# A change to a kernel

A Trainium2 kernel in raw Bass. Each change is traced through the code before it is run; then its result is given, and at the end why.

## The inputs

From the reference program:

~~~python
kernel_name = 'mk_adaln_d2_jaxref_r8_752cd1'
~~~

The reference program's inputs, by name, type and shape:

~~~text
L0_attn_x: float32 [4, 256, 256]
L0_attn_Wq: float32 [256, 2048]
L0_attn_Wk: float32 [256, 2048]
L0_attn_Wv: float32 [256, 2048]
L0_attn_Wz: float32 [256, 2048]
L0_attn_Wa: float32 [256, 16]
L0_attn_Wb: float32 [256, 16]
L0_attn_conv_q_w: float32 [2048, 4]
L0_attn_conv_k_w: float32 [2048, 4]
L0_attn_conv_v_w: float32 [2048, 4]
L0_attn_norm_w: float32 [2048]
L0_attn_Wout: float32 [2048, 256]
L0_ffn_lut: float32 [16]
L0_ffn_gate_idx: int32 [688, 256]
L0_ffn_up_idx: int32 [688, 256]
L0_ffn_down_idx: int32 [256, 688]
L0_c: float32 [4, 256]
L0_wmod: float32 [256, 1536]
L1_attn_wq_codes: float32 [256, 2048]
L1_attn_wq_scales: float32 [8, 2048]
L1_attn_bq: float32 [2048]
L1_attn_wk_codes: float32 [256, 2048]
L1_attn_wk_scales: float32 [8, 2048]
L1_attn_bk: float32 [2048]
L1_attn_wv_codes: float32 [256, 2048]
L1_attn_wv_scales: float32 [8, 2048]
L1_attn_bv: float32 [2048]
L1_attn_wo_codes: float32 [2048, 256]
L1_attn_wo_scales: float32 [64, 256]
L1_attn_bo: float32 [256]
L1_ffn_norm_w: float32 [256]
L1_ffn_gate_w: float32 [32, 256]
L1_ffn_w13: float32 [32, 256, 256]
L1_ffn_w2: float32 [32, 128, 256]
L1_ffn_shared_gate_w: float32 [256, 128]
L1_ffn_shared_up_w: float32 [256, 128]
L1_ffn_shared_down_w: float32 [128, 256]
L1_c: float32 [4, 256]
L1_wmod: float32 [256, 1536]
~~~

## The kernel

This version passes the check below. Parts that the changes do not touch are left out, as marked.

~~~python
from contextlib import ExitStack
import concourse.bass as bass
from concourse import mybir
ALU = mybir.AluOpType
ACT = mybir.ActivationFunctionType
AX = mybir.AxisListType
F32 = mybir.dt.float32
F32R = mybir.dt.float32r
I32 = mybir.dt.int32
U32 = mybir.dt.uint32
P = 128
B, S, D = 4, 256, 256
T = B * S
KC = D // P
NT = T // P
HN = NT // 2
H, HD, TAPS = 16, 128, 4
# ... lines 18 to 29 left out
E, TOPK, CAP = 32, 4, 256
NE = E + 1
ROW = D + E
# ... lines 33 to 37 left out
EW = 3 * D
# ... lines 39 to 44 left out
C_ID, C_ONE, C_INV, C_STRICT, C_MASK, C_SEAM, C_COS, C_SIN, C_IOTA, C_TOK = 0, 128, 256, 384, 512, 640, 643, 899, 1155, 1187
# ... lines 46 to 49 left out
REUSED = {"moe_T": "a0_q", "moe_x_hi": "a0_k", "moe_x_lo": "a0_v", "moe_ahead": "a0_w_hi", "moe_w_hi": "a0_ssq", "moe_w_lo": "a0_ssq_s", "moe_up_0": "a0_z", "moe_up_1": "a0_S", "moe_act": "a0_A",
          "moe_silu": "a0_o", "moe_eo_0": "a0_g", "moe_eo_1": "a0_gT", "moe_down": "a0_vT", "moe_xt": "a0_v_tok",
          "moe_sh_up": "a0_rc_k", "moe_mask": "a0_rc_q", "moe_count": "a0_rqk", "moe_sum": "a0_tap_k", "moe_xt_ps": "a0_gT_sb",
# ... lines 53 to 57 left out
def build(nc, a, out, b_rows, code_rows):
    ctx = ExitStack()
    slot_rows = nc.dram_tensor("slot_rows", (SLOTS, ROW), F32, kind="Internal").ap()
    out_rows = nc.dram_tensor("out_rows", (T * TOPK, D), F32, kind="Internal").ap()
# ... lines 62 to 64 left out
    def sg(name):
        name = REUSED.get(name, name)
        if name not in named:
            named[name] = ctx.enter_context(nc.semaphore(name))
        return named[name]
    def norm(tag, step, k=KC - 1):
        order = [t for t in ("n0a", "n0b", "r0", "n1a", "n1b", "n2a", "n2b", "n3a", "n4a", "n3b", "n4b")
                 if t not in {"mean": "r0 n4a n4b", "centred": "r0 n4a n4b", "scaled": "r0 n4a n4b", "out": "r0 n4a n4b", "sq": "r0",
                              "var": "r0", "std": "n0a n0b r0 n1a n1b n2a n2b"}.get(step, "").split()]
# ... lines 74 to 76 left out
    def at(name, n):
        return sg(name), n + (H if name in REUSED else 0)
# ... lines 79 to 89 left out
    def rows_back(j, n):
        return loaded_last(f"moe_xb{2 * j + n}" if j < TOPK - 1 else f"moe_w{n}")
# ... lines 92 to 99 left out
    with ctx:
        psum = ctx.enter_context(nc.psum_tensor("psum", [P, 8 * 512], F32))[:, :]
        def bank(i, n=512):
            return psum[:, i * 512:i * 512 + n]
        x_t, h_t = sb("x_t", KC * T), sb("h_t", KC * T)
        cst, par_in = sb("cst", C_ALL), sb("par_in", M_ALL)
        G, halves, lut_w_r = twice("G", H * T, H * T + LUTC)
# ... lines 107 to 109 left out
        ident, ones, inv_d = cst[:, C_ID:C_ID + P], cst[:, C_ONE:C_ONE + P], cst[:, C_INV:C_INV + P]
# ... lines 111 to 121 left out
        mod = [few(6 * KC * B), few(6 * KC * B)]
        msgn, mabs = few(6 * KC * B), few(6 * KC * B)
        stat, rstd, neg_half = few(NT), few(NT), few(2 * NT)
        ct = [few(KC * B), few(KC * B)]
# ... lines 126 to 129 left out
        ga_bo = few(KC * B)
# ... lines 131 to 136 left out
        UPPER = 3 * (B * (S + PAD)) + 9 * T + TAPS + 3 * BAND
# ... lines 138 to 149 left out
        UW = B * (S + PAD)
# ... lines 151 to 170 left out
        v_last, sgb, fc, fsq, fb = sqq, [sqq[:, 0:512], sqq[:, 512:1024]], sqk, ze, A[:, 0:T]
# ... lines 172 to 187 left out
        (wo_c,) = carve(H * D, base=15 * T + 4 * QKV + 4 * QK)
        wo_s = G[:, 12 * T:12 * T + H * D]
# ... lines 190 to 201 left out
        w4, place = carve(NT * TOPK, 2 * E, base=at_x)
        e_halves = carve(*[2 * CAP] * 4, *[2 * D] * 4, base=at_x + NT * TOPK + 2 * E, of=arena_r)
        x_h, x_l, w_h, w_l = e_halves[0:2], e_halves[2:4], e_halves[4:6], e_halves[6:8]
        names = ("eq", "prod", "lg", "ex", "mk", "rank", "val", "far", "m8", "mi", "mif", "slot_f", "slot_i", "mx", "sm", "less", "nth")
        routes = carve(*[TOPK * HN * E, TOPK * HN * E, *[HN * E] * 6, HN * 8, HN * 8, HN * 8, HN * TOPK, HN * TOPK, HN, HN, HN * TOPK * TOPK, HN * TOPK] * 2,
# ... lines 207 to 216 left out
        sgs, aas, y0, _, o4 = carve_g(EW, T, T, KC * T, NT * ROW, NT * TOPK * D)
# ... lines 218 to 226 left out
        (diag3,) = carve_g(EW, T)
# ... lines 228 to 236 left out
        def by_batch(v):
            return v.rearrange("p (b s) -> p b s", b=B)
# ... lines 239 to 246 left out
        def modv(l, w, k, b):
            c = (w * KC + k) * B + b
# ... lines 249 to 265 left out
        def part_var_pe(pe, tag, sq, at_bank=5):
            for t in range(HN):
                for k in range(KC):
                    pe.wait_ge(*norm(tag, "sq", k))
                    i = nc.tensor.matmul(bank(at_bank)[:, t:t + P], part(sq, k)[:, t * P:t * P + P], inv_d,
                                         start=(k == 0), stop=(k == KC - 1), skip_group_check=True)
# ... lines 272 to 275 left out
        def part_square_act(act, tag, c, sq):
            for k in range(KC):
                act.wait_ge(*norm(tag, "centred", k))
                nc.scalar.activation(part(sq, k), part(c, k), ACT.Square).then_inc(norm(tag, "sq")[0], 1)
        def part_centre_dve(dve, tag, n, c, at_bank=4):
            dve.wait_ge(*norm(tag, "mean"))
            for k in range(KC):
                nc.vector.tensor_tensor(part(c, k), half(x_t, k, n), bank(at_bank), ALU.subtract).then_inc(norm(tag, "centred")[0], 1)
        def part_stat_dve(dve, tag, n, at_bank=5):
            dve.wait_ge(*norm(tag, "var"))
            nc.vector.tensor_scalar(stat[:, n * HN:(n + 1) * HN], bank(at_bank)[:, 0:HN], 1.0, 1e-5, ALU.mult, ALU.add)\
                .then_inc(norm(tag, "stat")[0], 1)
# ... lines 288 to 291 left out
        def part_diag_dve(dve, tag, n, d):
            dve.wait_ge(*norm(tag, "rstd"))
            nc.vector.tensor_tensor(by_tile(d[:, 0:512]), over_tiles(ident, HN), over_cols(rstd[:, n * HN:(n + 1) * HN], P), ALU.mult)\
# ... lines 295 to 318 left out
        def half_var_pe(pe, tag, n, at_bank):
            for t in range(HN):
                for k in range(KC):
                    pe.wait_ge(*norm(tag, "sq", k))
                    c = k * T + (n * HN + t) * P
                    i = nc.tensor.matmul(bank(at_bank)[:, t:t + P], ln_sq[:, c:c + P], inv_d,
                                         start=(k == 0), stop=(k == KC - 1), skip_group_check=True)
# ... lines 326 to 340 left out
        def half_diag_dve(dve, tag, n, r):
            nc.vector.tensor_tensor(by_tile(half(ln_b, 0, n)), over_tiles(ident, HN), over_cols(r[:, n * HN:(n + 1) * HN], P), ALU.mult)\
# ... lines 343 to 386 left out
        def turns0(eng, turn):
            turn(0, 0, 0, (1, 4), 0)
            turn(1, 0, 1, (1, 2, 4), 0)
            with eng.Fori(0, (H - 4) // 4) as i:
# ... lines 391 to 399 left out
        def turns1(eng, turn):
            turn(1, 0, 1, (1, 2))
            with eng.Fori(1, H // 2) as i:
# ... lines 403 to 412 left out
        def _(sp):
# ... lines 414 to 434 left out
            def diagonals(par):
                return bass.AP(tensor=bands.tensor, offset=par * P * BAND, ap=[[BAND + 1, P], [WIDE, NT], [1, TAPS]])
            def scatter(h, par):
                c = bass.ds(h * NT * TAPS, NT * TAPS)
                sp.dma_start(diagonals(par), by_tile(gates[:, c], TAPS)).then_inc(sg(f"a0_lags{par}"), 16)
            def turn(h, hh, par, ahead):
# ... lines 441 to 456 left out
                sp.dma_start(out_rows.rearrange("(h p r) c -> h p r c", h=H, p=P)[h],
                             nil.unsqueeze(1).broadcast_to([P, T * TOPK // (H * P), D])).then_inc(sg("moe_fill"), 16)
# ... lines 459 to 468 left out
            with sp.Fori(1, H // 2 - 1) as i:
# ... lines 470 to 472 left out
            turn(H - 1, H // 2 - 1, 1, False)
            sp.wait_ge(sg("a0_z"), H)
            sp.dma_start(lut_idx[:, 0:LPRE], a["idx_pre"]).then_inc(sg("in_idx"), 16)
            sp.dma_start(wout[:, 0:H * D // 2], a["w_out"][:, 0:H * D // 2]).then_inc(again("in_wout_a")[0], 16)
            sp.dma_start(lut_idx[:, LPRE:LUTC - LPOST].rearrange("p (h c) -> p h c", c=LW),
                         a["idx"].rearrange("h p c -> p h c")).then_inc(again("in_idx_b")[0], 16)
            sp.dma_start(wout[:, H * D // 2:H * D], a["w_out"][:, H * D // 2:H * D]).then_inc(sg("in_wout_b"), 16)
            sp.dma_start(lut_idx[:, LUTC - LPOST:LUTC], a["idx_post"]).then_inc(again("in_idx_c")[0], 16)
            sp.wait_ge(sg("a0_sq_rows"), 16 * H)
            sp.dma_start(sq_in, sq_rows).then_inc(again("in_sq")[0], 16)
            def load1(h):
                sp.dma_start(code, a["qkv_codes"][h]).then_inc(sg("a1_code"), 16)
                for g in range(4):
                    sp.dma_start(scl[32 * g:32 * g + 32, :], a["qkv_scales"][h][g:g + 1, :].broadcast_to([32, QKV]))\
                        .then_inc(sg("a1_code"), 16)
            sp.wait_ge(sg("attn_out"), 2 * KC)
# ... lines 489 to 500 stand in the diff
            for e in range(WRING):
                sp.dma_start(we[e], a["w_moe"][e]).then_inc(sg(f"moe_w{e}"), 16)
            sp.dma_start(wsh, a["w_moe"][E]).then_inc(sg("moe_wsh"), 16)
            sp.wait_ge(sg("attn_out"), 4 * KC)
            for e in range(WRING, WRING + AHEAD):
                sp.dma_start(we_of(e), a["w_moe"][e]).then_inc(sg("moe_ahead"), 16)
            def load_rows(e):
                sp.dma_start(xb[e % RING].rearrange("p (r c) -> p r c", c=ROW),
                             slot_rows[e * CAP:(e + 1) * CAP, :].rearrange("(r p) c -> p r c", p=P))\
                    .then_inc(sg(f"moe_xb{e % RING}"), 16)
            sp.wait_ge(*at("moe_in", 16 * NT * TOPK))
            sp.wait_ge(*at("moe_wov_ps", 1))
            for e in range(RING):
                load_rows(e)
            def load_choice(j, parts=2):
                for wait in scattered(E - TOPK + j):
                    sp.wait_ge(*wait)
                for n in range(parts):
                    c = slice(n * NT // parts, (n + 1) * NT // parts)
                    sp.dma_start(o4.rearrange("p (t j c) -> p t j c", t=NT, j=TOPK)[:, c, j],
                                 out_rows.rearrange("(t p j) c -> p t j c", t=NT, j=TOPK)[:, c, j]).then_inc(rows_back(j, n)[0], 16)
# ... lines 522 to 542 left out
            load_choice(3, B)
            for b in range(B):
# ... lines 545 to 547 left out
            sp.wait_ge(sg("out_written"), 16 * B)
        @block.tensor
        def _(pe):
            def modulation(l, at_bank, ws):
                for f in range(ws[0] * KC, (ws[-1] + 1) * KC):
                    for k in range(KC):
                        i = nc.tensor.matmul(bank(at_bank)[:, f * B:f * B + B],
                                             wmod[l][:, k * 6 * D + f * P:k * 6 * D + f * P + P],
                                             ct[l][:, k * B:k * B + B], start=(k == 0), stop=(k == KC - 1))
# ... lines 557 to 571 left out
            def by_halves(dst, w_h, w_l, x_h, x_l, start, stop):
                nc.tensor.matmul(dst, w_l, x_h, start=start, stop=False, skip_group_check=True)
                nc.tensor.matmul(dst, w_h, x_l, start=False, stop=False, skip_group_check=True)
                return nc.tensor.matmul(dst, w_h, x_h, start=False, stop=stop, skip_group_check=True)
# ... lines 576 to 583 left out
            def turn_ba():
                pe.wait_ge(sg("ba_sb"), 2)
                for s in range(TAPS):
                    for t in range(NT):
                        i = nc.tensor.transpose(lag_block(s)[:, t * 2 * H:t * 2 * H + 2 * H], ba_sb[:, t * P + s:t * P + s + P],
                                                ident[0:2 * H, 0:2 * H])
# ... lines 590 to 612 left out
            def turn(h, hh, par, st, zq):
                def project0(dst, j, n):
                    return halves0(dst, par, j, n)
                def squared_sums(j, s):
                    for i in range(NT):
                        n = j * NT + i
                        m = nc.tensor.matmul(bank(7)[:, n:n + P], sqr[s][:, i * P:i * P + P], ones,
                                             start=True, stop=True, skip_group_check=True)
# ... lines 621 to 637 left out
                if 3 in st:
                    pe.wait_ge(sg("a0_g"), h - 1)
                    for i in range(NT):
                        t = nc.tensor.transpose(g_block(i), sz[1 - zq][par][:, i * P:i * P + P], ident)
# ... lines 642 to 659 left out
                if 2 in st:
                    pe.wait_ge(sg("a0_conv_v"), 3 * h)
                    pe.wait_ge(sg("a0_silu_v"), evens(h))
                    for i in range(NT):
                        t = nc.tensor.transpose(slot(0)[:, i * P:i * P + P], cv[1 - par][:, i * P:i * P + P], ident)
# ... lines 665 to 687 left out
                if 2 in st:
# ... lines 689 to 692 left out
                    for i in range(NT):
                        nc.tensor.matmul(slot(1)[:, i * P:i * P + P], A[:, i * WIDE:i * WIDE + P], v_at[:, i * P:i * P + P],
                                         start=(i % 4 == 0), stop=(i % 2 == 0), skip_group_check=True)
                    for i in range(1, NT, 2):
                        c = (i - 1) * WIDE + P
                        m = nc.tensor.matmul(slot(1)[0:PAD, i * P:i * P + P], A[:, c:c + PAD], v_at[:, (i - 1) * P:i * P],
                                             start=False, stop=True, skip_group_check=True)
# ... lines 700 to 718 left out
            part_var_pe(pe, "n1a", fsq)
# ... lines 720 to 758 left out
            half_mean_pe(pe, "n1b", 1, 1)
            gate_up(0, 2)
            gate_up(0, 3)
            part_var_pe(pe, "n1b", fsq)
# ... lines 763 to 765 left out
            pe.wait_ge(*norm("n1b", "stat"))
            modulation(1, 5, range(6))
            part_spread_pe(pe, "n1b", fb)
            pe.wait_ge(sg("lut_done"), LCH)
            down(0)
            pe.wait_ge(*norm("n1b", "out"))
# ... lines 772 to 794 left out
            def turn1(h, hh, par, st):
# ... lines 796 to 807 left out
                def turned(b):
# ... lines 809 to 811 left out
                    for i in range(2):
                        for j in range(2):
                            t = nc.tensor.transpose(bank(6 + b % 2)[:, j * S + i * P:j * S + i * P + P],
                                                    prob[b % 2][:, i * S + j * P:i * S + j * P + P], ident)
# ... lines 816 to 844 left out
                if 2 in st:
                    pe.wait_ge(sg("a1_lo"), 3 * h + 2 if 1 in st else 3 * h)
                    pe.wait_ge(sg("a1_pt_lo"), 4 * h)
                    for b in range(B):
                        for j in range(2):
                            c, t = slice((2 * b + j) * P, (2 * b + j + 1) * P), slice(b * 512 + j * S, b * 512 + j * S + S)
                            m = by_halves(slot(1)[:, b * S:b * S + S], v_h[old][:, c], v_l[old][:, c], pt_h[:, t], pt_l[:, t],
                                          j == 0, j == 1)
                    m.then_inc(sg("a1_o"), 1)
            pe.wait_ge(sg("in_lo"), 3 * KC)
            pe.wait_ge(sg("a1_w_lo"), 1)
            project_by_halves(slot(0), 0, 0, (0,))
            half_mean_pe(pe, "n2b", 1, 3)
            project_by_halves(slot(1), 0, 1, (0,))
            part_var_pe(pe, "n2b", gsq)
            v_tiles(slot(3), 0, range(0, HN))
            part_spread_pe(pe, "n2b", gb)
            pe.wait_ge(sg("in_lo"), 4 * KC)
            project_by_halves(slot(0), 0, 0, (1,)).then_inc(sg("a1_q"), 1)
# ... lines 864 to 870 stand in the diff
                pe.wait_ge(*norm(tag, "out"))
                for t in range(HN):
                    for k in range(KC):
                        c = k * T + (n * HN + t) * P
                        i = nc.tensor.matmul(bank(6 + n)[:, t * E:t * E + E], h_t[:, c:c + P], gate_rms[:, k * E:k * E + E],
                                             start=(k == 0), stop=(k == KC - 1))
                i.then_inc(sg("moe_logits"), 1)
            def turned_rows(n):
                pe.wait_ge(sg("xr"), KC * (n + 1))
                for t in range(HN):
                    for k in range(KC):
                        c = k * T + (n * HN + t) * P
                        i = nc.tensor.transpose(bank(n + 2 * (t // 2))[:, (t % 2) * D + k * P:(t % 2) * D + k * P + P],
                                                xr[:, c:c + P], ident)
                    if t % 2:
                        i.then_inc(sg("moe_xt_ps"), 1)
            def counts_before():
                pe.wait_ge(*at("moe_mask", 1))
                for t in range(HN):
                    nc.tensor.matmul(count_at(1).rearrange("p (t e) -> p t e", e=E), ones,
                                     over_tiles(route[0]["mk"][:, t * E:t * E + E], HN),
                                     start=(t == 0), stop=False, skip_group_check=True)
            def counts(n):
                pe.wait_ge(*at("moe_mask", n + 1))
                for s in range(HN):
                    i = nc.tensor.matmul(count_at(n)[:, s * E:HN * E], ones if s else strict, route[n]["mk"][:, 0:(HN - s) * E],
                                         start=(n == 0 and s == 0), stop=(s == HN - 1), skip_group_check=True)
# ... lines 898 to 919 left out
            for n in range(2):
                for m in range(KC):
                    for h in range(H):
                        i = nc.tensor.matmul(bank(2 * m + n), wo_c[:, h * D + m * P:h * D + m * P + P],
# ... lines 924 to 943 left out
            for t in range(NT):
                i = nc.tensor.transpose(psum[0:E, 6 * 512 + t * P:6 * 512 + t * P + P],
                                        route[t // HN]["far"][:, (t % HN) * E:(t % HN) * E + E], ident)
            i.then_inc(sg("moe_wov_ps"), 1)
            def turn_rows(e):
# ... lines 949 to 951 left out
                for k in range(KC):
                    for r in range(2):
                        i = nc.tensor.transpose(bank(e % 2)[:, k * CAP + r * P:k * CAP + r * P + P],
                                                xb[e % RING][:, r * ROW + k * P:r * ROW + k * P + P], ident)
# ... lines 956 to 973 left out
                                         we_of(e)[:, 2 * D:EW], start=True, stop=True)
                i.then_inc(sg("moe_down"), 1)
            pe.wait_ge(*at("moe_y0", 2 * KC))
            pe.wait_ge(*at("moe_wov_sb", 1))
            turn_rows(0)
            turn_rows(1)
            up_e(0)
            for e in range(E):
                if e + 2 < E:
                    turn_rows(e + 2)
                if e + 1 < E:
                    up_e(e + 1)
                down_e(e)
            for r in range(2):
                pe.wait_ge(*at(f"moe_over{r}", 16 * (E // 2)))
            pe.wait_ge(*at("moe_diag", 1))
            for b in range(B):
# ... lines 991 to 1009 stand in the diff
            for l in range(2):
                nc.scalar.activation(ct[l], ct[l], ACT.Silu).then_inc(sg("silu_c"), 1)
            part_square_act(act, "n0a", n0_c[0], n0_sq[0])
            part_square_act(act, "n0b", n0_c[1], n0_sq[1])
            def copy_ba():
                act.wait_ge(sg("ba_ps"), 1)
                nc.scalar.activation(ba_sb[:, 0:T], psum[0:2 * H, 4 * 512:4 * 512 + T], ACT.Copy).then_inc(sg("ba_sb"), 1)
            def tanh_gates():
                act.wait_ge(sg("a_sb"), 5)
                nc.scalar.activation(gates, gates, ACT.Tanh).then_inc(sg("gate_tanh"), 1)
            def upper0(h, hh, par):
                act.wait_ge(sg(f"a0_w{par}"), 16 * (hh + 1))
                if since(h, 2):
                    act.wait_ge(sg("a0_v"), h - 1)
                nc.scalar.activation(w_hi[par], wh[par][:, 0:QKV], ACT.Copy).then_inc(sg("a0_w_hi"), 1)
            def silu_and_tap(h, w, s, dst):
# ... lines 1026 to 1038 left out
                nc.scalar.activation(by_batch(dst), by_batch(u[s])[:, :, 0:S], ACT.Copy,
                                     scale=par_in[:, bass.ds(M_CW + (w * H + h) * TAPS, 1)]).then_inc(sg("a0_tap_" + s), 1)
            def lut_act(c):
                o, n = lut_cols(c)
                act.wait_ge(sg("lut_b0"), c + 1)
                if c >= 2:
                    act.wait_ge(sg("lut_done"), c - 1)
                for p in range(1, PAIRS):
                    i = nc.scalar.activation(lut_v[c % 2][:, (p - 1) * LC:(p - 1) * LC + n], lut_b0[c % 2][:, 0:n], ACT.Identity,
                                             bias=lut[:, 2 * p:2 * p + 1], scale=lut_step[:, p:p + 1])
                i.then_inc(sg("lut_v"), 1)
                act.wait_ge(sg("lut_bits"), c + 1)
                nc.scalar.activation(lut_w[:, o:o + n], lut_b0[c % 2][:, 0:n], ACT.Identity, bias=lut[:, 0:1],
                                     scale=lut_step[:, 0:1]).then_inc(sg("lut_v0"), 1)
            def turn(h, hh, par, st, zq):
                if 3 in st:
                    act.wait_ge(sg("a0_o"), h - 1)
                    act.wait_ge(sg("a0_rqk"), h - 1)
                    for i in range(NT):
                        m = nc.scalar.activation(G[:, bass.ds((h - 2) * T + i * P, P)], slot(1)[:, i * P:i * P + P], ACT.Copy,
# ... lines 1059 to 1065 left out
                    nc.scalar.activation(v_tok, G[:, bass.ds(h * T - KC * T, T)], ACT.Square).then_inc(sg("a0_sqo"), 1)
# ... lines 1067 to 1075 left out
                if is_last(h, H + 1):
                    lut_act(2)
                if 3 in st:
                    act.wait_ge(sg("a0_gT"), h - 1)
                    act.wait_ge(sg("a0_sqo"), h - 1)
                    nc.scalar.activation(G[:, bass.ds((h - 2) * T, T)], psum[:, 4 * 512:4 * 512 + T], ACT.Copy,
                                         scale=par_in[:, bass.ds(M_NW + h - 2, 1)]).then_inc(sg("a0_gT_sb"), 1)
# ... lines 1083 to 1100 left out
                if is_last(h):
                    lut_act(0)
# ... lines 1103 to 1112 left out
                if is_last(h):
                    lut_act(1)
# ... lines 1115 to 1127 left out
            lut_act(3)
            lut_act(4)
            act.wait_ge(*norm("r0", "spread"))
            nc.scalar.activation(rb, psum[:, 4 * 512:4 * 512 + T], ACT.Copy).then_inc(sg("rms_sb"), 1)
            lut_act(5)
            lut_act(6)
            part_square_act(act, "n1a", fc, fsq)
            lut_act(7)
            lut_act(8)
            lut_act(9)
            def upper_x(n):
                for k in range(KC):
                    act.wait_ge(*norm(("n1a", "n1b")[n], "out", k))
                    nc.scalar.activation(part(xf[n][0], k), half(h_t, k, n), ACT.Copy).then_inc(sg("f_x_hi"), 1)
            def upper_gate_up(m):
                act.wait_ge(sg("lut_done"), -(-2 * UPC // LC))
                act.wait_ge(sg("a0_sq_rows"), 16 * H)
                nc.scalar.activation(up_tile(wg_h, m), up_tile(lut_w, m), ACT.Copy).then_inc(sg("f_w_hi"), 1)
            def upper_down():
                act.wait_ge(sg("lut_done"), LCH)
                act.wait_ge(sg("attn_out"), 2 * KC)
                for j in range(2):
                    nc.scalar.activation(down_part(wd_h, j), down_part(lut_w[:, 2 * UPC:LUTC], j), ACT.Copy).then_inc(sg("f_w_hi"), 1)
            def upper_h(n, m):
                r = min(P, INTER - m * P)
# ... lines 1153 to 1158 stand in the diff
                act.wait_ge(sg("f_g"), s + 1)
                if s >= 2:
                    act.wait_ge(sg("f_h"), s - 1)
                nc.scalar.activation(sgb[s % 2][0:r, :], ffn_bank(n, m, 0)[0:r, :], ACT.Silu).then_inc(sg("f_silu"), 1)
            def upper_in(n):
                for k in range(KC):
                    act.wait_ge(*norm(("n2a", "n2b")[n], "out", k))
                    nc.scalar.activation(half(g_h, k, n), half(h_t, k, n), ACT.Copy).then_inc(sg("in_hi"), 1)
# ... lines 1167 to 1188 stand in the diff
            upper_h(0, 5)
            upper_gate_up(0)
            upper_gate_up(1)
            upper_x(1)
            silu_f(1, 0)
            silu_f(1, 1)
            upper_h(1, 0)
            silu_f(1, 2)
            upper_h(1, 1)
            part_square_act(act, "n2a", gc, gsq)
            for m in range(3, MT):
# ... lines 1200 to 1207 stand in the diff
                old = 1 - par
                def expo(b):
                    n = 4 * (h - 1) + b
                    act.wait_ge(sg("a1_nmax"), n + 1)
                    if b >= 2:
                        act.wait_ge(sg("a1_T"), n - 1)
                    elif since(h, 2):
                        act.wait_ge(sg("a1_T"), n - 1)
                    for i in range(2):
                        e = nc.scalar.activation(prob[b % 2][:, i * S:i * S + S], bank(4 + b % 2)[:, i * S:i * S + S], ACT.Exp,
                                                 bias=nmax[:, 2 * b + i:2 * b + i + 1], scale=SCALE,
                                                 accum_out=rsum[:, 2 * b + i:2 * b + i + 1])
                    e.then_inc(sg("a1_exp"), 1)
                def pt_upper(b):
                    act.wait_ge(sg("a1_T"), 4 * (h - 1) + b + 1)
                    nc.scalar.activation(pt_h[:, b * 512:b * 512 + 512], bank(6 + b % 2), ACT.Copy).then_inc(sg("a1_pt_hi"), 1)
                if 1 in st and since(h, 1):
# ... lines 1225 to 1228 left out
                if 1 in st:
                    act.wait_ge(sg("a1_q"), h + 1)
                    nc.scalar.activation(q_h[par], slot(0), ACT.Identity, bias=par_in[:, bass.ds(M_BQKV + h, 1)])\
# ... lines 1232 to 1237 left out
                if 1 in st:
                    act.wait_ge(sg("a1_k"), h + 1)
                    nc.scalar.activation(k_h, slot(1), ACT.Identity, bias=par_in[:, bass.ds(M_BQKV + H + h, 1)])\
# ... lines 1241 to 1311 left out
            for t in range(NT):
                o = t * TOPK * D
                act.wait_ge(*rows_back(0, t // HN))
                nc.scalar.activation(o4[:, o:o + D], o4[:, o:o + D], ACT.Copy, scale=w4[:, t * TOPK:t * TOPK + 1])\
                    .then_inc(sg("moe_scaled"), 1)
        @block.vector
        def _(dve):
            def modulation(l, at_bank, ws, ps, base):
                n = KC * B
# ... lines 1321 to 1355 left out
            part_centre_dve(dve, "n0a", 0, n0_c[0], 4)
            dve.wait_ge(sg("in_x1"), 16)
            part_centre_dve(dve, "n0b", 1, n0_c[1], 6)
            part_stat_dve(dve, "n0a", 0, 5)
            lower0(0, 0)
            part_diag_dve(dve, "n0a", 0, n0_d[0])
            part_stat_dve(dve, "n0b", 1, 7)
# ... lines 1363 to 1408 left out
            def lut_dve(c):
                o, n = lut_cols(c)
                if c + 1 < LCH:
                    low_bit(c + 1)
                if c:
                    dve.wait_ge(sg("lut_done"), c)
                for k in range(1, 4):
                    i = nc.vector.tensor_scalar(lut_bit(k, n), lut_idx[:, o:o + n], 1 << k, None, ALU.bitwise_and)
                i.then_inc(sg("lut_bits"), 1)
                dve.wait_ge(sg("lut_bits"), c + 1)
                dve.wait_ge(sg("lut_v"), c + 1)
                def v(p):
                    return lut_v[c % 2][:, (p - 1) * LC:(p - 1) * LC + n] if p else lut_w[:, o:o + n]
                for k in range(1, 4):
                    for p in range(PAIRS - (1 << k), -1, -(1 << k)):
                        if k == 1 and p == 0:
                            dve.wait_ge(sg("lut_v0"), c + 1)
                        i = nc.vector.copy_predicated(v(p), lut_bit(k, n), v(p + (1 << (k - 1))))
                    if k < 3:
                        i.then_inc(sg("lut_sel"), 1)
                        dve.wait_ge(sg("lut_sel"), 2 * c + k)
                i.then_inc(sg("lut_done"), 1)
            def turn(h, hh, par, st, zq):
                def conv(w, s, dst, js=range(1, TAPS)):
                    dve.wait_ge(sg("a0_tap_" + s), h + 1)
                    for j in js:
                        if j > 1:
                            dve.wait_ge(sg("a0_conv_" + s), 3 * h + j - 1)
                        nc.vector.scalar_tensor_tensor(by_batch(dst), by_batch(u[s])[:, :, j:j + S],
                                                       par_in[:, bass.ds(M_CW + (w * H + h) * TAPS + j, 1)],
                                                       by_batch(dst), ALU.mult, ALU.add).then_inc(sg("a0_conv_" + s), 1)
                def cos_part(s):
                    dve.wait_ge(sg("a0_conv_" + s), 3 * h + 3)
                    nc.vector.tensor_tensor(by_batch(rot[s]), by_batch(c_[s]), over_tiles(cos_t, B), ALU.mult)\
                        .then_inc(sg("a0_rc_" + s), 1)
                def sin_part(s):
                    if since(h, 1):
                        dve.wait_ge(sg("a0_rope_" + s), 32 * h)
                    nc.vector.tensor_tensor(by_batch(sw[s]), by_batch(c_[s]), over_tiles(sin_t, B), ALU.mult)\
# ... lines 1448 to 1450 left out
                if 3 in st:
                    dve.wait_ge(sg("a0_on"), h - 1)
                    z = sz[1 - zq][par]
                    nc.vector.tensor_tensor(z, G[:, bass.ds((h - 2) * T, T)], z, ALU.mult).then_inc(sg("a0_g"), 1)
# ... lines 1455 to 1461 left out
                if is_last(h):
# ... lines 1463 to 1466 left out
                    lut_dve(0)
# ... lines 1468 to 1491 left out
                if is_last(h):
                    lut_dve(1)
# ... lines 1494 to 1499 left out
            def attn_half(n):
                dve.wait_ge(sg("rms_sb"), 1)
                for k in range(KC):
                    dve.wait_ge(sg("attn_out"), KC * n + k + 1)
                    nc.vector.tensor_tensor(part(fc, k), out_bank(n, k), rb[:, n * 512:n * 512 + 512], ALU.mult).then_inc(sg("y"), 1)
                dve.wait_ge(sg("y"), KC * (n + 1))
                residual_half(dve, n, GA, lambda k: part(fc, k))
                dve.wait_ge(sg("x_new"), KC * (n + 1))
# ... lines 1508 to 1512 left out
            def product_f(n, m):
                r, s = min(P, INTER - m * P), n * MT + m
                dve.wait_ge(sg("f_u"), s + 1)
                dve.wait_ge(sg("f_silu"), s + 1)
                nc.vector.tensor_tensor(hsb[0:r, m * 512:m * 512 + 512], ffn_bank(n, m, 1)[0:r, :], sgb[s % 2][0:r, :], ALU.mult)\
                    .then_inc(sg("f_h"), 1)
# ... lines 1519 to 1528 left out
            def lower_gate_up(m):
                dve.wait_ge(*at("f_w_hi", f_w_hi_at(m)))
                if m in in_full:
                    dve.wait_ge(sg("f_u"), m + 1)
                nc.vector.tensor_tensor(up_tile(lut_w_r, m), up_tile(lut_w, m), up_tile(wg_h, m).bitcast(F32), ALU.subtract)\
                    .then_inc(sg("f_w_lo"), 1)
# ... lines 1535 to 1544 left out
            lut_dve(2)
            dve.wait_ge(*again("in_sq"))
            nc.vector.tensor_reduce(stat, by_tile(sq_in), AX.X, ALU.add).then_inc(sg("rms_sum"), 1)
            dve.wait_ge(sg("rms_sum"), 1)
            nc.vector.tensor_scalar(stat, stat, 1.0 / (H * HD), 1e-6, ALU.mult, ALU.add).then_inc(norm("r0", "stat")[0], 1)
            lut_dve(3)
            dve.wait_ge(*norm("r0", "rstd"))
            nc.vector.tensor_tensor(by_tile(fb), over_tiles(ident, NT), over_cols(rstd, P), ALU.mult).then_inc(norm("r0", "diag")[0], 1)
            lut_dve(4)
            attn_half(0)
            lut_dve(5)
            part_centre_dve(dve, "n1a", 0, fc)
            lut_dve(6)
            part_stat_dve(dve, "n1a", 0)
            lut_dve(7)
            part_diag_dve(dve, "n1a", 0, fb)
            lut_dve(8)
# ... lines 1562 to 1586 stand in the diff
            lower_h(0, 4)
            lower_h(0, 5)
            part_modulate_dve(dve, "n1b", 1, 0, fc, SB_, CB)
            lower_gate_up(0)
            lower_x(1)
            lower_gate_up(1)
            modulation(1, 5, range(6), 3, 6)
            ffn_half(0)
            product_f(1, 0)
            product_f(1, 1)
            lower_h(1, 0)
            part_centre_dve(dve, "n2a", 0, gc)
            product_f(1, 2)
            lower_h(1, 1)
            product_f(1, 3)
            lower_h(1, 2)
            part_stat_dve(dve, "n2a", 0)
            product_f(1, 4)
            part_diag_dve(dve, "n2a", 0, gb)
            lower_h(1, 3)
            product_f(1, 5)
# ... lines 1608 to 1612 left out
            part_centre_dve(dve, "n2b", 1, gc)
            part_stat_dve(dve, "n2b", 1)
# ... lines 1615 to 1617 left out
            def turn1(h, hh, par, st):
# ... lines 1619 to 1635 left out
                def lower(n, dst, src, upper, bias=None):
# ... lines 1637 to 1639 left out
                    else:
                        m = nc.vector.scalar_tensor_tensor(dst, src, par_in[:, bass.ds(M_BQKV + bias, 1)], upper.bitcast(F32),
# ... lines 1642 to 1669 left out
                if 2 in st:
                    dve.wait_ge(sg("a1_o"), h)
                    nc.vector.tensor_scalar(G[:, bass.ds((h + OS - 1) * T, T)], slot(1), par_in[:, bass.ds(M_BQKV + 2 * H + h - 1, 1)],
# ... lines 1673 to 1675 left out
            for k in range(KC):
                for b in range(B):
                    c = (GA * KC + k) * B + b
                    i = nc.vector.tensor_tensor(ga_bo[:, k * B + b:k * B + b + 1], mod[1][:, c:c + 1],
                                                par_in[:, M_BO + k:M_BO + k + 1], ALU.mult)
            i.then_inc(sg("mod"), 1)
            nc.vector.tensor_scalar(tok4, tok_id, float(TOPK), None, ALU.mult)
# ... lines 1683 to 1687 left out
            for k in range(KC):
                for b in range(B):
                    c = slice(k * T + b * S, k * T + b * S + S)
                    i = nc.vector.tensor_scalar(x_t[:, c], x_t[:, c], ga_bo[:, k * B + b:k * B + b + 1], None, ALU.add)
# ... lines 1692 to 1713 left out
            def chosen_half(n):
                r = route[n]
                mk = by_tile(r["mk"], E)
                eq4, prod4 = (r[v].rearrange("p (j t e) -> p j t e", j=TOPK, e=E) for v in ("eq", "prod"))
                mine = by_tile(r["mif"], 8)[:, :, 0:TOPK]
                less = r["less"].rearrange("p (t j i) -> p t j i", j=TOPK, i=TOPK)
                nth = by_tile(r["nth"], TOPK)
# ... lines 1721 to 1730 left out
                done(nc.vector.tensor_tensor(eq4, iota_e.unsqueeze(1).unsqueeze(1).broadcast_to([P, TOPK, HN, E]),
                                             mine.rearrange("p t j -> p j t").unsqueeze(3).broadcast_to([P, TOPK, HN, E]), ALU.is_equal))
                nc.vector.tensor_reduce(mk, eq4.rearrange("p j t e -> p t e j"), AX.X, ALU.add).then_inc(sg("moe_mask"), 1)
                nc.vector.tensor_tensor(by_tile(r["lg"], E), by_tile(here, E), over_cols(by_tile(r["m8"], 8)[:, :, 0], E), ALU.subtract)
                done(nc.vector.tensor_tensor(less, mine.unsqueeze(2).broadcast_to([P, HN, TOPK, TOPK]),
                                             mine.unsqueeze(3).broadcast_to([P, HN, TOPK, TOPK]), ALU.is_lt))
# ... lines 1737 to 1740 left out
                done(nc.vector.tensor_tensor(prod4, eq4, nth.rearrange("p t j -> p j t").unsqueeze(3).broadcast_to([P, TOPK, HN, E]),
# ... lines 1742 to 1746 left out
            def placed_half(n):
                r, here = route[n], count_at(n)
                eq4, prod4 = (r[v].rearrange("p (j t e) -> p j t e", j=TOPK, e=E) for v in ("eq", "prod"))
# ... lines 1750 to 1753 left out
                done(nc.vector.tensor_tensor(prod4, eq4, by_tile(r["val"], E).unsqueeze(1).broadcast_to([P, TOPK, HN, E]), ALU.mult))
                done(nc.vector.tensor_reduce(r["slot_f"].rearrange("p (j t) -> p j t", j=TOPK), prod4, AX.X, ALU.add))
                nc.vector.tensor_copy(r["slot_i"].bitcast(I32), r["slot_f"]).then_inc(sg("moe_slot"), 1)
            def weighed_half(n):
                r = route[n]
                ex, w4h = by_tile(r["ex"], E), by_tile(w4[:, n * HN * TOPK:(n + 1) * HN * TOPK], TOPK)
                less = r["less"].rearrange("p (t j i) -> p t j i", j=TOPK, i=TOPK)
                nth, m8v = by_tile(r["nth"], TOPK), by_tile(r["m8"], 8)[:, :, 0:TOPK]
# ... lines 1762 to 1769 left out
                done(nc.vector.tensor_tensor(less, nth.unsqueeze(2).broadcast_to([P, HN, TOPK, TOPK]),
                                             iota_e[:, 0:TOPK].unsqueeze(1).unsqueeze(3).broadcast_to([P, HN, TOPK, TOPK]), ALU.is_equal))
                done(nc.vector.tensor_tensor(less, less, m8v.unsqueeze(2).broadcast_to([P, HN, TOPK, TOPK]), ALU.mult))
# ... lines 1773 to 1821 left out
            for e in range(E):
# ... lines 1823 to 1828 left out
                if 4 <= e < 4 + KC * B:
# ... lines 1830 to 1839 left out
            for t in range(NT):
                i = nc.vector.tensor_scalar(diag3[:, t * P:t * P + P], ident, w4[:, t * TOPK + 3:t * TOPK + 4], None, ALU.mult)
            i.then_inc(sg("moe_diag"), 1)
            def choice_added(j, t):
                rows = o4[:, t * TOPK * D:(t + 1) * TOPK * D]
                dve.wait_ge(*rows_back(j, t // HN))
                if j == 1:
                    dve.wait_ge(*at("moe_scaled", t + 1))
                else:
                    dve.wait_ge(*at("moe_sum", t + 1))
                nc.vector.scalar_tensor_tensor(rows[:, 0:D], rows[:, j * D:(j + 1) * D], w4[:, t * TOPK + j:t * TOPK + j + 1],
                                               rows[:, 0:D], ALU.mult, ALU.add).then_inc(sg("moe_sum"), 1)
            def last_e(b):
                dve.wait_ge(*at("moe_routed", b + 1))
                for k in range(KC):
                    c = slice(k * T + b * S, k * T + b * S + S)
                    dve.wait_ge(sg("y"), 2 * KC + b * KC + k + 1)
                    nc.vector.scalar_tensor_tensor(x_t[:, c], bank(KC * b + k, S), modv(1, GB, k, b), x_t[:, c], ALU.mult, ALU.add)\
                        .then_inc(sg("y_out"), 1)
            for t in range(NT):
# ... lines 1860 to 1868 stand in the diff
            nc.gpsimd.memset(neg_half, -0.5).then_inc(sg("pool_set"), 1)
            nc.gpsimd.memset(eps5, 1e-5)
            nc.gpsimd.memset(eps6, 1e-6)
            nc.gpsimd.memset(nil, 0.0)
            nc.gpsimd.memset(ba_sb[:, T:T + PAD], 0.0).then_inc(sg("ba_sb"), 1)
            nc.gpsimd.memset(nowhere.bitcast(I32), NOWHERE).then_inc(sg("pool_fill"), 1)
            for s in "qkv":
                nc.gpsimd.memset(by_batch(u[s])[:, :, 0:PAD], 0.0)
            nc.gpsimd.memset(qr[:, T:T + TAPS], 0.0).then_inc(sg("pool_set"), 1)
            pool.wait_ge(sg("pool_set"), 1)
            part_rstd_pool(pool, "n0a", 0)
            part_rstd_pool(pool, "n0b", 1)
            pool.wait_ge(sg("sq_nil"), 48)
            def turn(h, hh, par, st):
                if 3 in st:
                    pool.wait_ge(sg("a0_sqo"), h - 1)
                    if since(h, 3):
# ... lines 1886 to 1899 left out
            for h in range(H + 2):
                turn(h, h // 2, h % 2, ((1,) if h < H else ()) + ((2,) if 0 < h <= H else ()) + ((3,) if h > 1 else ()))
            rstd_pool(pool, "r0")
            part_rstd_pool(pool, "n1a", 0)
            def weights(h, par):
                pool.wait_ge(sg("a1_code"), 80 * (h + 1))
                if since(h, 2):
                    pool.wait_ge(sg("a1_v"), h - 1)
                nc.gpsimd.tensor_tensor(w1[par], code, scl, ALU.mult).then_inc(sg("a1_wmul"), 1)
            def weights_lower(h, par):
                pool.wait_ge(sg("a1_w_hi"), h + 1)
                nc.gpsimd.tensor_tensor(w1_l[par], w1[par][:, 0:QK], w1_h[par].bitcast(F32), ALU.subtract)\
                    .then_inc(sg("a1_w_lo"), 1)
            part_rstd_pool(pool, "n1b", 1)
            part_rstd_pool(pool, "n2a", 0)
            weights(0, 0)
            weights_lower(0, 0)
# ... lines 1917 to 1928 stand in the diff
                pool.wait_ge(*at("moe_dst", n + 1))
                pool.wait_ge(*at("moe_slot", n + 1))
                pool.wait_ge(*at("moe_xt", t // 2 + 1))
                for j in range(TOPK):
                    c = j * HN + t % HN
                    nc.gpsimd.indirect_dma_start(
                        slot_rows, bass.IndirectOffsetOnAxis(r["slot_i"].bitcast(I32)[:, c:c + 1], 0),
                        xt[:, t * ROW:(t + 1) * ROW], None, bounds_check=SLOTS - 1, oob_is_err=False).then_inc(sg("moe_in"), 16)
            for e in range(E):
                pool.wait_ge(*at("moe_place", e + 1))
                pool.wait_ge(*at(f"moe_eo_{e % 2}", e // 2 + 1))
                for r in range(2):
                    c = 2 * e + r
                    nc.gpsimd.indirect_dma_start(
                        out_rows, bass.IndirectOffsetOnAxis(place.bitcast(I32)[:, c:c + 1], 0),
                        eo[e % RING][:, r * D:(r + 1) * D], None, bounds_check=T * TOPK - 1, oob_is_err=False)\
                        .then_inc(sg(f"moe_sc{e % RING}"), 16)
def kernel(**inputs):
# ... lines 1947 to 2010 left out
    return np.ascontiguousarray(y.reshape(P, KC, B, S).transpose(2, 3, 1, 0)).reshape(B, S, D)
~~~

## The check

Each version is built for the chip and then run in the instruction-level simulator with its race detector on. The run must end, and the outputs must be finite and agree with the reference within bounds. A version can fail by a data race, a semaphore race, a deadlock, NaN or inf, wrong values, a read of memory that it has not written, or a refusal by the build. The simulator fills memory that was never written with NaN and refuses most reads of bytes that still belong to an earlier tile. The race detector takes semaphore waits and drains, with what follows from them, as order. Queue order serves between TensorE's matmuls and transposes, except in the row-tile case below; on another engine it does not order a compute instruction's write after an earlier compute instruction's read, whatever the distance. It also counts as data races, when nothing orders them, two engines on one PSUM bank and 32-partition quadrant, reads included; two matmuls from different row tiles of one tiling mode into one bank and quadrant; and two Pool instructions in which different Q7 cores both read or both write the same 16 partitions, the cores being counted from each operand's start partition. A wait on an engine's compute instruction covers its earlier compute instructions. Most reads of SBUF or PSUM bytes last written under another tensor's name are refused, padding included.

## Change 1, to the kernel above

~~~diff
--- before.py
+++ after.py
@@ -489,12 +489,14 @@
             sp.dma_start(wmod[1], a["wmod1"]).then_inc(again("in_wmod1")[0], 16)
             sp.wait_ge(sg("f_u"), 2 * MT)
             load1(0)
+            sp.wait_ge(sg("a1_wmul"), 1)
+            load1(1)
             sp.wait_ge(sg("f_down"), 2 * KC)
             sp.dma_start(wo_c, a["wo_codes"]).then_inc(sg("in_wo"), 16)
             for g in range(4):
                 sp.dma_start(wo_s[32 * g:32 * g + 32, :], a["wo_scales"][g:g + 1, :].broadcast_to([32, H * D]))\
                     .then_inc(sg("in_wo"), 16)
-            with sp.Fori(1, H) as h:
+            with sp.Fori(2, H) as h:
                 sp.wait_ge(sg("a1_wmul"), h)
                 load1(h)
             sp.wait_ge(sg("a1_o"), H)
@@ -864,7 +866,7 @@
             project_by_halves(slot(1), 0, 1, (1,)).then_inc(sg("a1_k"), 1)
             v_tiles(slot(3), 0, range(HN, NT)).then_inc(sg("a1_v"), 1)
             turns1(pe, turn1)
-            pe.wait_ge(sg("a1_womul"), 1)
+            pe.wait_ge(sg("a1_womul"), H)
             pe.wait_ge(sg("a1_o_sb"), H)
             def logits(n):
                 tag = ("n3a", "n3b")[n]
@@ -991,19 +993,20 @@
                 for m in range(KC):
                     nc.tensor.matmul(bank(KC * b + m, S), over[0:E, m * P:m * P + P], wov_t[0:E, b * S:b * S + S],
                                      start=True, stop=False, skip_group_check=True)
+            def choice(t, j):
+                for m in range(KC):
+                    o = (t * TOPK + j) * D + m * P
+                    i = nc.tensor.matmul(bank(KC * (t // 2) + m)[:, (t % 2) * P:(t % 2) * P + P], o4[:, o:o + P],
+                                         diag3[:, t * P:t * P + P] if j else ident,
+                                         start=False, stop=(j == 3), skip_group_check=True)
+                return i
+            for t in range(NT):
+                pe.wait_ge(*at("moe_sum", NT + t + 1))
+                choice(t, 0)
             for b in range(B):
-                for j in (0, 3):
-                    if j:
-                        pe.wait_ge(*rows_back(3, b))
-                    for t in (2 * b, 2 * b + 1):
-                        if j == 0:
-                            pe.wait_ge(*at("moe_sum", NT + t + 1))
-                        for m in range(KC):
-                            o = (t * TOPK + j) * D + m * P
-                            i = nc.tensor.matmul(bank(KC * b + m)[:, (t % 2) * P:(t % 2) * P + P], o4[:, o:o + P],
-                                                 diag3[:, t * P:t * P + P] if j else ident,
-                                                 start=False, stop=(j == 3), skip_group_check=True)
-                i.then_inc(sg("moe_routed"), 1)
+                pe.wait_ge(*rows_back(3, b))
+                choice(2 * b, 3)
+                choice(2 * b + 1, 3).then_inc(sg("moe_routed"), 1)
         @block.scalar
         def _(act):
             act.wait_ge(sg("in_c"), 32)
@@ -1153,6 +1156,8 @@
                 act.wait_ge(sg("f_h"), n * MT + m + 1)
                 nc.scalar.activation(hsb_h[m][0:r, :], hsb[0:r, m * 512:m * 512 + 512], ACT.Copy).then_inc(sg("f_h_hi"), 1)
             upper_x(0)
+            upper_gate_up(2)
+            upper_gate_up(3)
             lut_act(10)
             def silu_f(n, m):
                 r, s = min(P, INTER - m * P), n * MT + m
@@ -1167,22 +1172,20 @@
             def upper_w1(h, par):
                 act.wait_ge(sg("a1_wmul"), h + 1)
                 nc.scalar.activation(w1_h[par], w1[par][:, 0:QK], ACT.Copy).then_inc(sg("a1_w_hi"), 1)
-            upper_gate_up(2)
-            upper_gate_up(3)
             silu_f(0, 0)
-            lut_act(11)
             upper_gate_up(4)
             silu_f(0, 1)
             upper_h(0, 0)
             upper_gate_up(5)
+            part_square_act(act, "n1b", fc, fsq)
             silu_f(0, 2)
             upper_h(0, 1)
-            lut_act(12)
-            part_square_act(act, "n1b", fc, fsq)
             silu_f(0, 3)
+            lut_act(11)
             upper_h(0, 2)
             silu_f(0, 4)
             upper_h(0, 3)
+            lut_act(12)
             upper_down()
             silu_f(0, 5)
             upper_h(0, 4)
@@ -1200,8 +1203,8 @@
                 silu_f(1, m)
                 upper_h(1, m - 1)
             upper_h(1, MT - 1)
+            upper_in(0)
             upper_w1(0, 0)
-            upper_in(0)
             part_square_act(act, "n2b", gc, gsq)
             upper_in(1)
             def turn1(h, hh, par, st):
@@ -1562,25 +1565,25 @@
             part_modulate_dve(dve, "n1a", 0, 0, fc, SB_, CB)
             lut_dve(9)
             lower_x(0)
+            attn_half(1)
+            lower_gate_up(2)
             lut_dve(10)
-            lower_gate_up(2)
-            attn_half(1)
             lower_gate_up(3)
             product_f(0, 0)
-            lut_dve(11)
+            part_centre_dve(dve, "n1b", 1, fc)
             product_f(0, 1)
             lower_h(0, 0)
             lower_gate_up(4)
-            part_centre_dve(dve, "n1b", 1, fc)
             product_f(0, 2)
             lower_gate_up(5)
+            product_f(0, 3)
+            lut_dve(11)
             lower_h(0, 1)
-            lut_dve(12)
-            product_f(0, 3)
+            part_stat_dve(dve, "n1b", 1)
             lower_h(0, 2)
-            part_stat_dve(dve, "n1b", 1)
             product_f(0, 4)
             part_diag_dve(dve, "n1b", 1, fb)
+            lut_dve(12)
             lower_h(0, 3)
             lower_down()
             product_f(0, 5)
@@ -1860,9 +1863,7 @@
                 choice_added(1, t)
             for t in range(NT):
                 choice_added(2, t)
-                if t > HN and t % 2:
-                    last_e((t - HN) // 2)
-            for b in range(2, B):
+            for b in range(B):
                 last_e(b)
         @block.gpsimd
         def _(pool):
@@ -1917,12 +1918,17 @@
             part_rstd_pool(pool, "n2b", 1)
             weights(1, 1)
             weights_lower(1, 1)
+            def weights_out(h):
+                nc.gpsimd.tensor_tensor(wo_c[:, bass.ds(h * D, D)], wo_c[:, bass.ds(h * D, D)], wo_s[:, bass.ds(h * D, D)], ALU.mult)\
+                    .then_inc(sg("a1_womul"), 1)
             pool.wait_ge(sg("in_wo"), 80)
-            nc.gpsimd.tensor_tensor(wo_c, wo_c, wo_s, ALU.mult).then_inc(sg("a1_womul"), 1)
             with pool.Fori(1, H // 2) as i:
                 for par in range(2):
                     weights(2 * i + par, par)
                     weights_lower(2 * i + par, par)
+                    weights_out(2 * i + par)
+            weights_out(0)
+            weights_out(1)
             pool.wait_ge(*at("moe_fill", 2 * 16 * H))
             for t in range(NT):
                 n, r = t // HN, route[t // HN]
~~~

### Trace

1. Hunks in order.
 - SP: `load1(1)` moves ahead of the `in_wo` loads behind `a1_wmul` 1, and the loop becomes `Fori(2, H)` (`code`, `scl`, `a1_code`).
 - PE: the wait on `a1_womul` goes from 1 to H = 16.
 - PE tail: all choice-0 matmuls come first, then choice 3 per batch (banks 0..7, `moe_sum`, `moe_routed`).
 - ACT: `upper_gate_up(2)`, `(3)`, `lut_act(11)`, `(12)` and the n1b square move.
 - ACT: `upper_in(0)` goes before `upper_w1(0, 0)`.
 - DVE: `attn_half(1)`, `lut_dve(10..12)`, and the centre and stat of n1b move.
 - DVE tail: every `last_e` follows every `choice_added`.
 - Pool: one whole `wo_c` multiply becomes 16 slices of 256 columns, heads 2..15 inside the loop, then 0 and 1.

2. SP loads. Does `code` get overwritten while it is read? `load1(0)` gives `a1_code` 80. `weights(0, 0)` waits for 80 and gives `a1_wmul` 1, and only then does `load1(1)` issue. At h = 2 the loop waits for `a1_wmul` 2, at h = 15 for 15. Each load follows the multiply that read the previous one, and the counts of 80·(h+1) stay exact.

3. Does the earlier `load1(1)` free `weights(1, 1)` too soon, now that its load is not behind `f_down` 2·KC? On Pool it still follows `part_rstd_pool(pool, "n2b", 1)`, which needs the second-half statistic. That statistic depends on the second FFN half, whose residual lines are left out. No printed line shows a gap.

4. Can SP deadlock at `a1_wmul` 1? Pool reaches `weights(0, 0)` after the n1b and n2a rstd. Neither needs the `in_wo` or `load1(1)` transfers that SP now holds back. No cycle is visible.

5. Layer-0 moves. In `upper_gate_up(2)`, ACT waits for `lut_done` ceil(2·UPC/LC) before it runs `lut_act(10)`. DVE has run `lut_dve(9)`, giving 10. UPC and LC are left out; the printed layout (gate and up against down) puts the gate/up part near two thirds of 13 chunks, about 9, so 10 should suffice. The `f_w_hi` order is unchanged: 2, 3, 4, 5, down, 0, 1.

6. `lut_act(11)` needs `lut_b0` 12, produced inside `lut_dve(10)` by `low_bit(11)`. `lut_act(12)` needs 13, produced in `lut_dve(11)`. Before `lut_dve(11)` DVE needs `f_silu` 4 for `product_f(0, 3)`. ACT issues `silu_f(0, 3)` before `lut_act(11)`, with `f_h` 2 already given. `upper_h(0, 3)` waits for `f_h` 4, given before `lut_dve(11)`. The chain advances.

7. n1b: the centre comes after `product_f(0, 0)`. The square precedes `silu_f(0, 2)` on ACT, and PE's variance follows `gate_up(0, 3)`. DVE takes the statistic after `product_f(0, 3)`, which fits the PE order.

8. MoE tail: choice 0 for t waits for `moe_sum` NT+t+1, which DVE gives without any `last_e`. `choice(2b+1, 3)` increments `moe_routed` to b+1, and `last_e(b)` waits for b+1. Batch b owns banks 2b and 2b+1, and the columns match the old code. No wait was lost: `moe_sum` covers choice 0, `rows_back(3, b)` covers choice 3.

9. Pool slices. Count: heads 2..15 give 14, plus 0 and 1, total 16, equal to PE's new wait. Width H·D = 4096 covers `wo_c`. `in_wo` 80 is five DMAs of 16. Operands are SBUF, legal for Pool.

10. Who else touches `wo_s`? `wo_s = G[:, 12 * T:12 * T + H * D]` is columns 12T..16T of G. DVE writes attention outputs with `G[:, bass.ds((h + OS - 1) * T, T)]`, head h-1 going to slot OS+h-1. OS is not printed. The view is H·T plus at most LUTC columns, so sixteen consecutive slots leave only a small OS (0 to about 4), and slot 15 is written in every case.

11. Was that safe before? The whole multiply ran on Pool ahead of `weights(2, 0)`, so a late head's output, needing later weights, followed every read of `wo_s`. Now the reads last until after Pool's loop. Slices 12..15 read slot 15 and slices 0..3 read slot 12.

12. Try OS = 4. Head 11 goes to slot 15 in turn 12, after `dve.wait_ge(sg("a1_o"), h)` with 12. Projection of head 12 needs at most `a1_w_lo` 13, which is `weights_lower(12)`. `weights_out(12)` comes after that on Pool, and its increment `a1_womul` is waited on only by PE after `turns1`. In the other direction, `weights(13)` waits for `a1_v` 12, head 11's values, which does not show head 11's output as written. So Pool's reads of slot 15 in `weights_out(12)` and `(13)` have no order against the DVE write.

13. Does another OS remove it? With OS = 0, head 15 writes slot 15 in the final turn, probably after slice 15, but head 12 writes slot 12 in turn 13 while `weights_out(0)` follows `weights(15)`, which waits for `a1_v` 14, head 13, and `weights_lower(15)`, which waits for `a1_w_hi` 16. No printed line orders those two either. With OS = 1, 2, 3, heads 14, 13, 12 write slot 15 in turns 15, 14, 13. Slices 15, 14, 13 each come just after the `a1_w_lo` increment that releases such a turn, so the gap is the same.

14. Could a later Pool wait close it? `weights_out` has no wait of its own and DVE's printed output lines wait only for `a1_o`. Pool's `a1_wmul` and `a1_w_lo` increments cover only earlier Pool instructions.

15. Values: with OS = 4, head 8 overwrites slot 12 in turn 9, long before `weights_out(0)` reads scales there after `weights(15)`. Those products would be wrong too, but that appears only at the final comparison, whereas the detector meets the unordered pair during the run.

16. Forecast: SP, layer-0 and tail moves appear to hold. The sliced multiply lets Pool read `wo_s` while DVE writes attention outputs over the same part of G, with no semaphore between them. A data race should be reported first, with wrong values behind it.

Verdict before the run: it fails with a data race (chance of passing: 4 in 100).

### Result

The version failed with a data race.

~~~text
RaceCondition: Single-core race (core 0)
WRITE(G) without proper synchronization with prior op READ(G) which is Pool instruction #152, but this WRITE is only synchronized with Pool instructions through #151.
Prior Instruction I-8167 :  PL TensorTensor out=[dt.float32@arena_set:R[Pool_tmp_8174][[24832, 128], [1, 256]]] in=[dt.float32@arena_set:R[Pool_tmp_8174][[24832, 128], [1, 256]], dt.float32@G_set:R[Pool_tmp_8180][[20672, 128], [1, 256]]] op=AluOpType.mult  update:S[a1_womul]++1
Current Instruction I-7071 : DVE TensorScalarPtr out=[dt.float32@G_set:R[DVE_tmp_7069][[20672, 128], [1, 1024]]] in=[dt.float32@psum_set+1024:[[4096, 128], [1, 1024]], dt.float32@par_in_set:R[DVE_tmp_7076][[388, 128], [1, 1]]] op0=AluOpType.add reverse0=False op1=AluOpType.bypass reverse1=False apply_transpose=False is_tensor_scalar_addr=False is_scalar_tensor_tensor=False is_tensor_tensor_scan=False negate_second_output=False  update:S[a1_o_sb]++1
~~~

## Trying a fix

Steps 11 to 14 found this: Pool #152, a `wo_s` slice read, lies one past #151, all that DVE's `a1_o_sb` write of G covers. Every slice needs to precede the `weights_lower` that releases its overwriting turn, from turn 9 on; two slices per head finish at head 9.

~~~diff
--- before.py
+++ after.py
@@ -1923,11 +1923,14 @@
                     .then_inc(sg("a1_womul"), 1)
             pool.wait_ge(sg("in_wo"), 80)
-            with pool.Fori(1, H // 2) as i:
+            with pool.Fori(1, 5) as i:
                 for par in range(2):
                     weights(2 * i + par, par)
                     weights_lower(2 * i + par, par)
-                    weights_out(2 * i + par)
-            weights_out(0)
-            weights_out(1)
+                    weights_out(4 * i + (2 * par - 4))
+                    weights_out(4 * i + (2 * par - 3))
+            with pool.Fori(5, H // 2) as i:
+                for par in range(2):
+                    weights(2 * i + par, par)
+                    weights_lower(2 * i + par, par)
             pool.wait_ge(*at("moe_fill", 2 * 16 * H))
             for t in range(NT):
~~~

Heads 2 to 9 take slices 0 to 15, so `a1_womul` still reaches 16. G is 20672 columns wide, so OS is at most 4: slot 12 is written from turn 9, slot 15 from turn 12. Slices 0 to 3 end at head 3 and 12 to 15 at head 9, before the releasing `weights_lower`. The risks are the split loop's indices and a hidden fault in the tail; both look small. Chance of passing: 86 in 100.

The patched version passed the check.

The run confirms the two-slice schedule under the check; the patched version was not run on a chip. It cures the fault and keeps sixteen slices, giving up the spread over heads 10 to 15. "Every slice needs to precede" is too strong: a DVE wait on `a1_womul` could also order a slice before its overwrite. That `weights_lower` releases the turn rests partly on left-out lines. No run tested the other hunks alone.

## Why change 1 failed

The rule is the check's: a wait on a compute instruction covers it and its engine's earlier compute instructions, so an increment on `weights_lower` says nothing of the slice that Pool issues next. A read must be ordered before a later write over its bytes.

In the passing kernel the single whole multiply stood before `weights(2, 0)`, ahead of every late head's weights, and that protected these lines.

A chip could be harmed: engines run in parallel unless a semaphore orders them, and overwritten scales give wrong weights.

The trace in hindsight. The forecast was right. Steps 10 to 14 decided it, and they hold: the overlap of `wo_s` with the outputs, and a slice placed just after the `a1_w_lo` increment that releases the turn. Row width 20672 minus 16384 leaves 4288 columns, so OS is at most 4, which bears out step 10's range. Steps 10, 12, 13 and 15 had to try values of the unprinted OS; their argument gives a race for each from 1 to 4, and the run shows it only for the kernel's own OS. Step 5 rested on a guess about UPC and LC, and step 3 on left-out residual lines; the patched version keeps both orders, so its pass settles them for the check. Step 15's wrong values were not seen, since the race ended the run; in the patched version the slices read their slots before those writes.

To carry over. When one multiply is split and spread through a loop on Pool, check for every slot that each piece's read of a reused region is ordered before the write over it: it stands before an increment, on one of Pool's compute instructions or drains, that the write comes after, or the writer waits on the piece's own increment.
